# Bounding the number of outstanding embedding-row gathers on the Pool queue

A Trainium2 kernel in raw Bass, reviewed for correctness before it was run.

## The reference

~~~python
import numpy as np
import jax
import jax.numpy as jnp
def _softmax(x, axis=-1):
    return jax.nn.softmax(x, axis=axis)
def _gelu(x):
    return jax.nn.gelu(x, approximate=True)
def _silu(x):
    return jax.nn.silu(x)
def _sigmoid(x):
    return jax.nn.sigmoid(x)
def _layernorm(x, axis=-1, eps=1e-05):
    m = jnp.mean(x, axis=axis, keepdims=True)
    v = jnp.var(x, axis=axis, keepdims=True)
    return (x - m) / jnp.sqrt(v + eps)
def _scatter_add(tgt, idx, src, axis=0):
    return tgt.at[idx].add(src)
def _segment_sum(src, seg, n):
    return jax.ops.segment_sum(src, seg, n)
kernel_name = 'mk_dlrm_tower_d1_rec_r8_ea4f64'
def setup_inputs(seed: int=0):
    np.random.seed(seed)
    _w = jnp.asarray
    def _rec_inputs():
        import jax
        import jax.numpy as jnp
        _tk = jax.random.key(seed)
        dense_ctx = jax.random.normal(jax.random.fold_in(_tk, 190), (1024, 16), jnp.float32)
        ids = jnp.stack([jax.random.randint(jax.random.fold_in(_tk, 200 + f), (1024,), 0, v, jnp.int32) for f, v in enumerate([1000, 12500, 125000, 12500, 125000, 1250, 1000, 1000, 1250, 125000, 1000, 12500, 125000, 125000, 1000, 1250, 125000, 12500, 125000, 12500, 1000, 12500, 125000, 125000, 125000, 1000, 125000, 1000, 1250, 1000, 125000, 12500])], axis=1)
        tbl_0 = 0.05 * jax.random.normal(jax.random.fold_in(_tk, 500 + 0), (1000, 16), jnp.float32)
        tbl_1 = 0.05 * jax.random.normal(jax.random.fold_in(_tk, 500 + 1), (12500, 16), jnp.float32)
        tbl_2 = 0.05 * jax.random.normal(jax.random.fold_in(_tk, 500 + 2), (125000, 16), jnp.float32)
        tbl_3 = 0.05 * jax.random.normal(jax.random.fold_in(_tk, 500 + 3), (12500, 16), jnp.float32)
        tbl_4 = 0.05 * jax.random.normal(jax.random.fold_in(_tk, 500 + 4), (125000, 16), jnp.float32)
        tbl_5 = 0.05 * jax.random.normal(jax.random.fold_in(_tk, 500 + 5), (1250, 16), jnp.float32)
        tbl_6 = 0.05 * jax.random.normal(jax.random.fold_in(_tk, 500 + 6), (1000, 16), jnp.float32)
        tbl_7 = 0.05 * jax.random.normal(jax.random.fold_in(_tk, 500 + 7), (1000, 16), jnp.float32)
        tbl_8 = 0.05 * jax.random.normal(jax.random.fold_in(_tk, 500 + 8), (1250, 16), jnp.float32)
        tbl_9 = 0.05 * jax.random.normal(jax.random.fold_in(_tk, 500 + 9), (125000, 16), jnp.float32)
        tbl_10 = 0.05 * jax.random.normal(jax.random.fold_in(_tk, 500 + 10), (1000, 16), jnp.float32)
        tbl_11 = 0.05 * jax.random.normal(jax.random.fold_in(_tk, 500 + 11), (12500, 16), jnp.float32)
        tbl_12 = 0.05 * jax.random.normal(jax.random.fold_in(_tk, 500 + 12), (125000, 16), jnp.float32)
        tbl_13 = 0.05 * jax.random.normal(jax.random.fold_in(_tk, 500 + 13), (125000, 16), jnp.float32)
        tbl_14 = 0.05 * jax.random.normal(jax.random.fold_in(_tk, 500 + 14), (1000, 16), jnp.float32)
        tbl_15 = 0.05 * jax.random.normal(jax.random.fold_in(_tk, 500 + 15), (1250, 16), jnp.float32)
        tbl_16 = 0.05 * jax.random.normal(jax.random.fold_in(_tk, 500 + 16), (125000, 16), jnp.float32)
        tbl_17 = 0.05 * jax.random.normal(jax.random.fold_in(_tk, 500 + 17), (12500, 16), jnp.float32)
        tbl_18 = 0.05 * jax.random.normal(jax.random.fold_in(_tk, 500 + 18), (125000, 16), jnp.float32)
        tbl_19 = 0.05 * jax.random.normal(jax.random.fold_in(_tk, 500 + 19), (12500, 16), jnp.float32)
        tbl_20 = 0.05 * jax.random.normal(jax.random.fold_in(_tk, 500 + 20), (1000, 16), jnp.float32)
        tbl_21 = 0.05 * jax.random.normal(jax.random.fold_in(_tk, 500 + 21), (12500, 16), jnp.float32)
        tbl_22 = 0.05 * jax.random.normal(jax.random.fold_in(_tk, 500 + 22), (125000, 16), jnp.float32)
        tbl_23 = 0.05 * jax.random.normal(jax.random.fold_in(_tk, 500 + 23), (125000, 16), jnp.float32)
        tbl_24 = 0.05 * jax.random.normal(jax.random.fold_in(_tk, 500 + 24), (125000, 16), jnp.float32)
        tbl_25 = 0.05 * jax.random.normal(jax.random.fold_in(_tk, 500 + 25), (1000, 16), jnp.float32)
        tbl_26 = 0.05 * jax.random.normal(jax.random.fold_in(_tk, 500 + 26), (125000, 16), jnp.float32)
        tbl_27 = 0.05 * jax.random.normal(jax.random.fold_in(_tk, 500 + 27), (1000, 16), jnp.float32)
        tbl_28 = 0.05 * jax.random.normal(jax.random.fold_in(_tk, 500 + 28), (1250, 16), jnp.float32)
        tbl_29 = 0.05 * jax.random.normal(jax.random.fold_in(_tk, 500 + 29), (1000, 16), jnp.float32)
        tbl_30 = 0.05 * jax.random.normal(jax.random.fold_in(_tk, 500 + 30), (125000, 16), jnp.float32)
        tbl_31 = 0.05 * jax.random.normal(jax.random.fold_in(_tk, 500 + 31), (12500, 16), jnp.float32)
        _rk = jax.random.fold_in(_tk, 7)
        W_top1 = 0.0693375 * jax.random.normal(jax.random.fold_in(_tk, 801), (208, 512), jnp.float32)
        W_top2 = 0.0441942 * jax.random.normal(jax.random.fold_in(_tk, 802), (512, 256), jnp.float32)
        W_top3 = 0.0625 * jax.random.normal(jax.random.fold_in(_tk, 803), (256, 1), jnp.float32)
        b_top1 = jnp.zeros((512,), jnp.float32)
        b_top2 = jnp.zeros((256,), jnp.float32)
        return (dense_ctx, ids, tbl_0, tbl_1, tbl_2, tbl_3, tbl_4, tbl_5, tbl_6, tbl_7, tbl_8, tbl_9, tbl_10, tbl_11, tbl_12, tbl_13, tbl_14, tbl_15, tbl_16, tbl_17, tbl_18, tbl_19, tbl_20, tbl_21, tbl_22, tbl_23, tbl_24, tbl_25, tbl_26, tbl_27, tbl_28, tbl_29, tbl_30, tbl_31, W_top1, b_top1, W_top2, b_top2, W_top3)
    dense_ctx, ids, tbl_0, tbl_1, tbl_2, tbl_3, tbl_4, tbl_5, tbl_6, tbl_7, tbl_8, tbl_9, tbl_10, tbl_11, tbl_12, tbl_13, tbl_14, tbl_15, tbl_16, tbl_17, tbl_18, tbl_19, tbl_20, tbl_21, tbl_22, tbl_23, tbl_24, tbl_25, tbl_26, tbl_27, tbl_28, tbl_29, tbl_30, tbl_31, W_top1, b_top1, W_top2, b_top2, W_top3 = _rec_inputs()
    def _L0_rec_setup():
        import jax, jax.numpy as jnp
        import numpy as np
        B, M, D = (2048, 32, 16)
        LAYERS = [64, 64, 64]
        key = jax.random.key(seed)
        ks = jax.random.split(key, 4)
        inp = {'embeddings': jax.random.normal(ks[0], (B, M, D), dtype=jnp.float32)}
        hk_1 = M
        for i, hk in enumerate(LAYERS):
            scale = (2.0 / (M * hk_1 + hk)) ** 0.5
            inp[f'W{i}'] = jax.random.normal(ks[i + 1], (M, hk_1, hk), dtype=jnp.float32) * scale
            hk_1 = hk
        return inp
    _L0_rec_all = _L0_rec_setup()
    _L0_rec_in = {k: v for k, v in _L0_rec_all.items() if k in ('W0', 'W1', 'W2')}
    del _L0_rec_all
    return {'dense_ctx': dense_ctx, 'ids': ids, 'tbl_0': tbl_0, 'tbl_1': tbl_1, 'tbl_2': tbl_2, 'tbl_3': tbl_3, 'tbl_4': tbl_4, 'tbl_5': tbl_5, 'tbl_6': tbl_6, 'tbl_7': tbl_7, 'tbl_8': tbl_8, 'tbl_9': tbl_9, 'tbl_10': tbl_10, 'tbl_11': tbl_11, 'tbl_12': tbl_12, 'tbl_13': tbl_13, 'tbl_14': tbl_14, 'tbl_15': tbl_15, 'tbl_16': tbl_16, 'tbl_17': tbl_17, 'tbl_18': tbl_18, 'tbl_19': tbl_19, 'tbl_20': tbl_20, 'tbl_21': tbl_21, 'tbl_22': tbl_22, 'tbl_23': tbl_23, 'tbl_24': tbl_24, 'tbl_25': tbl_25, 'tbl_26': tbl_26, 'tbl_27': tbl_27, 'tbl_28': tbl_28, 'tbl_29': tbl_29, 'tbl_30': tbl_30, 'tbl_31': tbl_31, 'W_top1': W_top1, 'b_top1': b_top1, 'W_top2': W_top2, 'b_top2': b_top2, 'W_top3': W_top3, 'L0_rec_W0': _L0_rec_in['W0'], 'L0_rec_W1': _L0_rec_in['W1'], 'L0_rec_W2': _L0_rec_in['W2']}
def reference(dense_ctx, ids, tbl_0, tbl_1, tbl_2, tbl_3, tbl_4, tbl_5, tbl_6, tbl_7, tbl_8, tbl_9, tbl_10, tbl_11, tbl_12, tbl_13, tbl_14, tbl_15, tbl_16, tbl_17, tbl_18, tbl_19, tbl_20, tbl_21, tbl_22, tbl_23, tbl_24, tbl_25, tbl_26, tbl_27, tbl_28, tbl_29, tbl_30, tbl_31, W_top1, b_top1, W_top2, b_top2, W_top3, L0_rec_W0, L0_rec_W1, L0_rec_W2):
    import jax
    import jax.numpy as jnp
    def _L0_rec_ref(embeddings, W0, W1, W2):
        import jax, jax.numpy as jnp
        import numpy as np
        B, M, D = (2048, 32, 16)
        LAYERS = [64, 64, 64]
        x0 = embeddings
        xk = x0
        outs = []
        for W in (W0, W1, W2):
            xk = jax.nn.relu(jnp.einsum('bmd,bhd,mhk->bkd', x0, xk, W))
            outs.append(jnp.sum(xk, axis=2))
        return jnp.concatenate(outs, axis=1)
    e = jnp.stack([tbl_0[ids[:, 0]], tbl_1[ids[:, 1]], tbl_2[ids[:, 2]], tbl_3[ids[:, 3]], tbl_4[ids[:, 4]], tbl_5[ids[:, 5]], tbl_6[ids[:, 6]], tbl_7[ids[:, 7]], tbl_8[ids[:, 8]], tbl_9[ids[:, 9]], tbl_10[ids[:, 10]], tbl_11[ids[:, 11]], tbl_12[ids[:, 12]], tbl_13[ids[:, 13]], tbl_14[ids[:, 14]], tbl_15[ids[:, 15]], tbl_16[ids[:, 16]], tbl_17[ids[:, 17]], tbl_18[ids[:, 18]], tbl_19[ids[:, 19]], tbl_20[ids[:, 20]], tbl_21[ids[:, 21]], tbl_22[ids[:, 22]], tbl_23[ids[:, 23]], tbl_24[ids[:, 24]], tbl_25[ids[:, 25]], tbl_26[ids[:, 26]], tbl_27[ids[:, 27]], tbl_28[ids[:, 28]], tbl_29[ids[:, 29]], tbl_30[ids[:, 30]], tbl_31[ids[:, 31]]], axis=1)
    z = _L0_rec_ref(e, L0_rec_W0, L0_rec_W1, L0_rec_W2)
    z = z.reshape(z.shape[0], -1)
    h = jnp.concatenate([z, dense_ctx], axis=1)
    h = jnp.maximum(h @ W_top1 + b_top1, 0.0)
    h = jnp.maximum(h @ W_top2 + b_top2, 0.0)
    y = h @ W_top3
    return y
_drawn_inputs = setup_inputs
def setup_inputs(seed=0):
    import zlib
    import numpy as np
    out = dict(_drawn_inputs(seed))
    spreads = {'b_top1': (0.0, 2.0), 'b_top2': (0.0, 0.8)}
    factors = {'tbl_0': 8.0,
     'tbl_1': 8.0,
     'tbl_2': 8.0,
     'tbl_3': 8.0,
     'tbl_4': 8.0,
     'tbl_5': 8.0,
     'tbl_6': 8.0,
     'tbl_7': 8.0,
     'tbl_8': 8.0,
     'tbl_9': 8.0,
     'tbl_10': 8.0,
     'tbl_11': 8.0,
     'tbl_12': 8.0,
     'tbl_13': 8.0,
     'tbl_14': 8.0,
     'tbl_15': 8.0,
     'tbl_16': 8.0,
     'tbl_17': 8.0,
     'tbl_18': 8.0,
     'tbl_19': 8.0,
     'tbl_20': 8.0,
     'tbl_21': 8.0,
     'tbl_22': 8.0,
     'tbl_23': 8.0,
     'tbl_24': 8.0,
     'tbl_25': 8.0,
     'tbl_26': 8.0,
     'tbl_27': 8.0,
     'tbl_28': 8.0,
     'tbl_29': 8.0,
     'tbl_30': 8.0,
     'tbl_31': 8.0,
     'L0_rec_W0': 3.639,
     'L0_rec_W1': 8.0,
     'L0_rec_W2': 8.0,
     'dense_ctx': 7.584}
    for name, (base, spread) in spreads.items():
        noise = np.random.default_rng([zlib.crc32(name.encode()), seed]).standard_normal(out[name].shape)
        drawn = base * np.exp(spread * noise) if base else spread * noise
        out[name] = jnp.asarray(drawn.astype(out[name].dtype))
    for name, factor in factors.items():
        out[name] = (out[name] * factor).astype(out[name].dtype)
    return out
~~~

## The kernel before

This version passed the check below.

~~~python
from contextlib import ExitStack
import concourse.bass as bass
from concourse import mybir
F32 = mybir.dt.float32
I32 = mybir.dt.int32
U32 = mybir.dt.uint32
ALU = mybir.AluOpType
RELU = mybir.ActivationFunctionType.Relu
SQUARE = mybir.ActivationFunctionType.Square
AX_X = mybir.AxisListType.X
B, M, D = 1024, 32, 16
K = 64
Q = 4
CHUNK = 512
PAIR = 2 * CHUNK
NP = B * D // PAIR
BP = PAIR // D
BC = CHUNK // D
GPP = BP // Q
T = M // Q
ST = 4
XT = 2
QB = 2
RING = 4
POOL_RING = 2
M_BUFS = 3
POOL_FROM = 3
F1, F2 = 512, 256
NCTX = 16
SLOTS = [(1, 0)]
for _p in range(1, NP):
    SLOTS += [(1, _p), (2, _p - 1)]
SLOTS += [(2, NP - 1)]
NS = len(SLOTS)
SLOT_OF = {s: i for i, s in enumerate(SLOTS)}
def v0_units(i):
    return 3 if i >= POOL_FROM else 4
UNIT_BASE = [0]
for _i in range(NS):
    UNIT_BASE.append(UNIT_BASE[-1] + v0_units(_i) + 4)
SUMS_AT = [(3, 5), (4, 6)] + [(0, 3)] * NS
POOL_SEQ = [("x", 2)]
for _i in range(POOL_FROM, NS):
    POOL_SEQ.append(("u", _i))
    if SLOTS[_i][0] == 1 and SLOTS[_i][1] + 1 < NP:
        POOL_SEQ.append(("x", SLOTS[_i][1] + 1))
POOL_AT = {s: i for i, s in enumerate(POOL_SEQ)}
def build(nc, ids, limits, tables, wa, wb, wd, sel, selt, w1, w2, wt1, bt1, wt2, bt2, wt3, dense, out):
    ctx = ExitStack()
    with ctx:
        def sb(name, shape, dt=F32):
            return ctx.enter_context(nc.sbuf_tensor(name, shape, dt))
        def pb(name, shape):
            return ctx.enter_context(nc.psum_tensor(name, shape, F32))
        def sem(name):
            return ctx.enter_context(nc.semaphore(name))
        x0_dram = nc.dram_tensor("x0_scratch", [NP, 2 * M, PAIR], F32).ap()
        ids_sb = sb("ids_sb", [128, NP * GPP], I32)
        lim_sb = sb("lim_sb", [128, 2])
        rows_sb = sb("rows_sb", [128, NP * GPP], U32)
        gath = [sb(f"gath{i}", [128, GPP, D]) for i in range(2)]
        x0c = [sb(f"x0c{i}", [2 * M, CHUNK]) for i in range(2)]
        x_rep = sb("x_rep", [128, PAIR])
        x_rot = sb("x_rot", [128, XT, PAIR])
        xsq = sb("xsq", [2 * M, CHUNK])
        sums_sq = sb("sums_sq", [128, QB, PAIR])
        m_rep = sb("m_rep", [128, M_BUFS * T, PAIR])
        wa_sb = sb("wa_sb", [128, ST, K])
        wb_sb = sb("wb_sb", [128, ST, K])
        w0_sb = sb("w0_sb", [128, ST, K])
        wd_sb = sb("wd_sb", [2 * M, K])
        wdiag_sb = sb("wdiag_sb", [2 * M, K])
        sel_sb = sb("sel_sb", [2 * M, QB, 128])
        selt_sb = sb("selt_sb", [128, QB, 2 * M])
        w_sb = [None, sb("w1_sb", [128, 2, T, K]), sb("w2_sb", [128, 2, T, K])]
        b1_sb = sb("b1_sb", [128, F1 // 128])
        b2_sb = sb("b2_sb", [128, F2 // 128])
        wt3_sb = sb("wt3_sb", [128, F2 // 128])
        state = [sb(f"state{l}", [128, CHUNK]) for l in range(3)]
        z_sb = [sb(f"z{l}_sb", [128, NP, BC]) for l in range(3)]
        xb = [sb(f"xb{i}", [128, PAIR]) for i in range(2)]
        prod = sb("prod", [128, RING, 2, PAIR])
        prod_pool = sb("prod_pool", [128, POOL_RING, 2, PAIR])
        spare = (NP - 3) % M_BUFS * T
        z01 = m_rep[:, spare, :]
        z2c = m_rep[0:K + NCTX, spare + 1, :]
        wt2_sb = m_rep[:, spare + 2, :].rearrange("p (c f) -> p c f", f=F2)
        wt1a = m_rep[:, spare + 3, 0:F1]
        wt1b = m_rep[0:K + NCTX, spare + 3, F1:2 * F1]
        h1 = prod[:, 0:2, :, :].rearrange("p a b c -> p (a b) c")
        h2 = prod[:, 2, :, :]
        y_sb = prod[0:1, 3, 0, :]
        rep = [pb(f"rep{v}", [128, PAIR]) for v in range(2)]
        acc1 = pb("acc1", [128, CHUNK])
        acc2 = pb("acc2", [128, CHUNK])
        pair_sum = pb("pair_sum", [128, PAIR])
        acc0 = pair_sum[:, 0:CHUNK]
        acc_of = [acc0, acc1, acc2]
        top = [rep[0][:, 0:CHUNK], rep[0][:, CHUNK:PAIR], rep[1][:, 0:CHUNK], rep[1][:, CHUNK:PAIR]]
        ids_in = sem("ids_in")
        w0_in = sem("w0_in")
        w1_in = sem("w1_in")
        w2_in = sem("w2_in")
        top_in = sem("top_in")
        rows_ready = sem("rows_ready")
        w0_summed = sem("w0_summed")
        w0_ready = sem("w0_ready")
        diag_summed = sem("diag_summed")
        diag_ready = sem("diag_ready")
        gathered = [sem(f"gathered{i}") for i in range(2)]
        x0_stored = sem("x0_stored")
        x0c_in = [sem(f"x0c_in{i}") for i in range(2)]
        x_in = sem("x_in")
        m_in = [[sem(f"m_in{i}_{j}") for j in range(T // 2)] for i in range(M_BUFS)]
        sums_ready = sem("sums_ready")
        sq_ready = sem("sq_ready")
        sq_used = sem("sq_used")
        xsq_ready = sem("xsq_ready")
        first_x = sem("first_x")
        first_rep = sem("first_rep")
        l0_done = sem("l0_done")
        rep0_ready = sem("rep0_ready")
        rep1_ready = sem("rep1_ready")
        xb_ready = sem("xb_ready")
        unit_ready = sem("unit_ready")
        unit_used = sem("unit_used")
        pool_ready = sem("pool_ready")
        pool_used = sem("pool_used")
        state_ready = [sem(f"state_ready{l}") for l in range(3)]
        z_ready = [sem(f"z_ready{l}") for l in range(3)]
        z_in = [sem(f"z_in{i}") for i in range(2)]
        top_ready = sem("top_ready")
        top_read = sem("top_read")
        y_ready = sem("y_ready")
        out_done = sem("out_done")
        def after(eng, s, count):
            if count > 0:
                eng.wait_ge(s, count)
        def m_tiles(p, t, n):
            first = p % M_BUFS * T + t
            return m_rep[:, first:first + n, :]
        def m_loaded(eng, p, j):
            eng.wait_ge(m_in[p % M_BUFS][j], 16 * Q * (p // M_BUFS + 1))
        def x_multiplied(eng, p):
            if p < 2:
                eng.wait_ge(first_x, p + 1)
            else:
                eng.wait_ge(pool_ready, POOL_AT[("x", p)] + 1)
        def slot_read(eng, i):
            eng.wait_ge(unit_ready, UNIT_BASE[i + 1])
            if i >= POOL_FROM:
                eng.wait_ge(pool_ready, POOL_AT[("u", i)] + 1)
        block = ctx.enter_context(nc.Block())
        @block.sync
        def _(sp):
            sp.dma_start(ids_sb[:, :], ids).then_inc(ids_in, 16)
            sp.dma_start(lim_sb[:, :], limits).then_inc(ids_in, 16)
            for p in range(NP):
                sp.wait_ge(gathered[p % 2], 16 * GPP * (p // 2 + 1))
                dst = x0_dram[p].rearrange("(again m) c -> again (m c)", again=2).rearrange("again (r c) -> r again c", c=PAIR // Q)
                src = gath[p % 2][:, :, :].rearrange("r g d -> r (g d)")
                sp.dma_start(dst, src[:, None, :].to_broadcast([128, 2, PAIR // Q])).then_inc(x0_stored, 16)
                sp.wait_ge(x0_stored, 16 * (p + 1))
                after(sp, l0_done, p - 1)
                for a in range(2):
                    sp.dma_start(x0c[p % 2][M * a:M * a + M, :],
                                 x0_dram[p, 0:M, CHUNK * a:CHUNK * a + CHUNK]).then_inc(x0c_in[p % 2], 16)
                if p > 0:
                    x_multiplied(sp, p - 1)
                rows = x0_dram[p, 0:1, :]
                src = bass.AP(rows.tensor, rows.offset, [[PAIR, M], [0, Q], [1, PAIR]])
                sp.dma_start(x_rep[:, :], src).then_inc(x_in, 16)
                for t in range(XT):
                    rows = x0_dram[p, 1 + Q * t:2 + Q * t, :]
                    src = bass.AP(rows.tensor, rows.offset, [[PAIR, M], [PAIR, Q], [1, PAIR]])
                    sp.dma_start(x_rot[:, t, :], src).then_inc(x_in, 16)
                if p >= M_BUFS:
                    slot_read(sp, SLOT_OF[(2, p - M_BUFS)])
                for j in range(T // 2):
                    for q in range(Q):
                        m = T * q + 2 * j
                        rows = x0_dram[p, m:m + 1, :]
                        src = bass.AP(rows.tensor, rows.offset, [[0, M], [1, 2 * PAIR]])
                        dst = m_tiles(p, 2 * j, 2)[M * q:M * q + M]
                        sp.dma_start(dst, src).then_inc(m_in[p % M_BUFS][j], 16)
            slot_read(sp, SLOT_OF[(2, NP - 3)])
            for src, dst in ((wt1[0:2 * K, :], wt1a), (wt1[2 * K:3 * K + NCTX, :], wt1b), (wt2, wt2_sb), (wt3, wt3_sb[:, :]),
                             (bt1, b1_sb[:, :]), (bt2, b2_sb[:, :]), (dense, z2c[K:K + NCTX, :])):
                sp.dma_start(dst, src).then_inc(top_in, 16)
            for half in range(2):
                ps = slice(NP // 2 * half, NP // 2 * half + NP // 2)
                for l, dst in ((0, z01[0:K, :]), (1, z01[K:2 * K, :]), (2, z2c[0:K, :])):
                    sp.wait_ge(z_ready[l], ps.stop)
                    v = dst.rearrange("k (p a b) -> k p a b", a=2, b=BC)
                    for a in range(2):
                        sp.dma_start(v[:, ps, a, :], z_sb[l][K * a:K * a + K, ps, :]).then_inc(z_in[half], 16)
            sp.wait_ge(y_ready, Q)
            sp.dma_start(out.rearrange("b one -> one b"), y_sb).then_inc(out_done, 16)
            sp.wait_ge(out_done, 16)
        @block.gpsimd
        def _(pool):
            def gather(first, count):
                for n in range(first, min(first + count, NP * GPP)):
                    p, g = n // GPP, n % GPP
                    if g == 0:
                        after(pool, x0_stored, 16 * (p - 1))
                    pool.indirect_dma_start(
                        out=gath[p % 2][:, g, :], out_offset=None, in_=tables,
                        in_offset=bass.IndirectOffsetOnAxis(ap=rows_sb[:, n:n + 1], axis=0),
                    ).then_inc(gathered[p % 2], 16)
            def product(at, in0, in1):
                if at < POOL_RING:
                    pool.wait_ge(l0_done, at + 1)
                else:
                    pool.wait_ge(pool_used, at - POOL_RING + 1)
                nc.gpsimd.tensor_tensor(prod_pool[:, at % POOL_RING], in0, in1[:, None, :].to_broadcast([128, 2, PAIR]),
                                        ALU.mult).then_inc(pool_ready, 1)
            def layer0_product(p):
                pool.wait_ge(x_in, 16 * (1 + XT) * (p + 1))
                product(POOL_AT[("x", p)], x_rot[:, :, :], x_rep)
            def unit(i):
                l, p = SLOTS[i]
                m_loaded(pool, p, T // 2 - 1)
                pool.wait_ge(xb_ready, i - POOL_FROM + 1)
                product(POOL_AT[("u", i)], m_tiles(p, T - 2, 2), xb[i % 2])
            pool.wait_ge(rows_ready, 1)
            gather(0, 56)
            layer0_product(2)
            gather(56, 16)
            ahead = 72
            for i in range(POOL_FROM, NS):
                l, p = SLOTS[i]
                if l == 1:
                    unit(i)
                    gather(ahead, 4)
                    if p + 1 < NP:
                        layer0_product(p + 1)
                    gather(ahead + 4, 2)
                    ahead += 6
                else:
                    gather(ahead, 5)
                    unit(i)
                    gather(ahead + 5, 5)
                    ahead += 10
        @block.vector
        def _(dve):
            dve.wait_ge(ids_in, 32)
            nc.vector.tensor_scalar(rows_sb[:, :], ids_sb[:, :], lim_sb[:, 0:1], lim_sb[:, 1:2],
                                    ALU.min, ALU.add).then_inc(rows_ready, 1)
            dve.wait_ge(w0_in, 5 * 16)
            nc.vector.tensor_tensor(w0_sb[:, 0:XT, :], wa_sb[:, 0:XT, :], wb_sb[:, 0:XT, :], ALU.add)
            nc.vector.tensor_tensor(wa_sb[:, XT:ST, :], wa_sb[:, XT:ST, :], wb_sb[:, XT:ST, :], ALU.add).then_inc(w0_summed, 1)
            dve.wait_ge(w0_summed, 1)
            nc.vector.tensor_scalar(w0_sb[:, XT:ST, :], wa_sb[:, XT:ST, :], 0.5, None, ALU.mult).then_inc(w0_ready, 1)
            dve.wait_ge(diag_summed, 1)
            nc.vector.tensor_tensor(wdiag_sb[:, :], wd_sb[:, :], acc1[0:2 * M, 0:K], ALU.subtract).then_inc(diag_ready, 1)
            def first_layer0(p):
                dve.wait_ge(x_in, 16 * (1 + XT) * (p + 1))
                nc.vector.tensor_tensor(prod_pool[:, p], x_rot[:, :, :], x_rep[:, None, :].to_broadcast([128, XT, PAIR]),
                                        ALU.mult).then_inc(first_x, 1)
            def unit(number, in0, in1):
                after(dve, unit_used, number - RING + 1)
                nc.vector.tensor_tensor(prod[:, number % RING], in0, in1[:, None, :].to_broadcast([128, 2, PAIR]),
                                        ALU.mult).then_inc(unit_ready, 1)
            def sum_d(l, p):
                dve.wait_ge(state_ready[l], p + 1)
                nc.vector.tensor_reduce(out=z_sb[l][:, p, :], in_=state[l][:, :].rearrange("k (b d) -> k b d", d=D),
                                        op=ALU.add, axis=AX_X).then_inc(z_ready[l], 1)
            first_layer0(0)
            dve.wait_ge(state_ready[0], 1)
            for v in range(2):
                for q in range(Q):
                    last = nc.vector.tensor_copy(rep[v][M * q:M * q + M, CHUNK:PAIR], state[0][K + M * v:K + M * v + M, :])
                last.then_inc(first_rep, 1)
            for i, (l, p) in enumerate(SLOTS):
                base, nv = UNIT_BASE[i], v0_units(i)
                if i >= POOL_FROM:
                    dve.wait_ge(xb_ready, i - POOL_FROM + 1)
                else:
                    dve.wait_ge(rep0_ready, i + 1)
                if i == 0:
                    dve.wait_ge(first_rep, 1)
                for u in range(nv):
                    m_loaded(dve, p, u)
                    unit(base + u, m_tiles(p, 2 * u, 2), rep[0])
                    if u == 1 and l == 1 and p < 2:
                        sum_d(0, p)
                    if u == 1 and l == 1 and p > 0:
                        sum_d(1, p - 1)
                dve.wait_ge(rep1_ready, i + 1)
                if i == 0:
                    dve.wait_ge(first_rep, 2)
                for u in range(T // 2):
                    m_loaded(dve, p, u)
                    unit(base + nv + u, m_tiles(p, 2 * u, 2), rep[1])
                    if i == 0 and u == 0:
                        first_layer0(1)
                    if u == 0 and l == 2 and p + 2 < NP:
                        sum_d(0, p + 2)
                    if u == 1 and l == 2 and p > 0:
                        sum_d(2, p - 1)
                    if u == 1 and i == NS - 1:
                        sum_d(1, NP - 1)
            sum_d(2, NP - 1)
            dve.wait_ge(top_ready, 2 * (F1 + F2) // 128 + 1)
            for j in range(2, Q):
                nc.vector.tensor_copy(y_sb[:, B // Q * j:B // Q * j + B // Q],
                                      top[0][M * j:M * j + 1, 0:B // Q]).then_inc(y_ready, 1)
        @block.scalar
        def _(act):
            for src, dst, signal in ((wa, wa_sb[:, :, :], w0_in), (wb, wb_sb[:, :, :], w0_in), (wd, wd_sb[:, :], w0_in),
                                     (selt, selt_sb[:, :, :], w0_in), (sel, sel_sb[:, :, :], w0_in),
                                     (w1, w_sb[1][:, :, :, :], w1_in), (w2, w_sb[2][:, :, :, :], w2_in)):
                act.dma_start(dst, src).then_inc(signal, 16)
            def relu_state(l, p):
                after(act, z_ready[l], p)
                if l < 2 and p > 0:
                    act.wait_ge(rep1_ready, SLOT_OF[(l + 1, p - 1)] + 1)
                nc.scalar.activation(state[l][:, :], acc_of[l][:, :], RELU).then_inc(state_ready[l], 1)
            def relu_slot(i):
                act.wait_ge(unit_used, UNIT_BASE[i + 1])
                if i >= POOL_FROM:
                    act.wait_ge(pool_used, POOL_AT[("u", i)] + 1)
                relu_state(*SLOTS[i])
            def relu0(p):
                act.wait_ge(l0_done, p + 1)
                relu_state(0, p)
            def square_x(p):
                act.wait_ge(x0c_in[p % 2], 32 * (p // 2 + 1))
                after(act, l0_done, p)
                nc.scalar.activation(xsq[:, :], x0c[p % 2][:, :], SQUARE).then_inc(xsq_ready, 1)
            def square(p, t):
                act.wait_ge(sums_ready, QB * p + t + 1)
                after(act, sq_used, p)
                nc.scalar.activation(sums_sq[:, t, :], pair_sum[:, :], SQUARE).then_inc(sq_ready, 1)
            def replicate(i, v, chunks=2):
                l, p = SLOTS[i]
                act.wait_ge(state_ready[l - 1], p + 1)
                for a in range(chunks):
                    for q in range(Q):
                        last = nc.scalar.copy(rep[v][M * q:M * q + M, CHUNK * a:CHUNK * a + CHUNK],
                                              state[l - 1][K * a + M * v:K * a + M * v + M, :])
                last.then_inc(rep1_ready if v else rep0_ready, 1)
            def copy_xb(i):
                if i < POOL_FROM:
                    return
                act.wait_ge(rep0_ready, i + 1)
                if i - 2 >= POOL_FROM:
                    act.wait_ge(pool_ready, POOL_AT[("u", i - 2)] + 1)
                nc.scalar.copy(xb[i % 2][:, :], rep[0][:, :]).then_inc(xb_ready, 1)
            square_x(0)
            square(0, 0)
            square(0, 1)
            relu0(0)
            replicate(0, 0, 1)
            replicate(0, 1, 1)
            for i, (l, p) in enumerate(SLOTS):
                nxt = p + 1 if l == 1 and p + 1 < NP else None
                if i > 0:
                    act.wait_ge(unit_ready, UNIT_BASE[i])
                    replicate(i, 1)
                if i == 0:
                    square_x(1)
                    square(1, 0)
                    square(1, 1)
                    relu0(1)
                elif i > 1 and nxt is not None:
                    square_x(nxt)
                    square(nxt, 0)
                if l == 2 and p + 2 < NP:
                    relu0(p + 2)
                at_once = 0 < i < NS - 1 and SLOTS[i + 1] == (2, SLOTS[i - 1][1])
                if at_once:
                    relu_slot(i - 1)
                if i + 1 < NS:
                    act.wait_ge(unit_ready, UNIT_BASE[i] + v0_units(i))
                    replicate(i + 1, 0)
                    copy_xb(i + 1)
                if i == 1:
                    square_x(nxt)
                    square(nxt, 0)
                    square(nxt, 1)
                elif i > 1 and nxt is not None:
                    square(nxt, 1)
                if i > 0 and not at_once:
                    relu_slot(i - 1)
            relu_slot(NS - 1)
            act.wait_ge(top_in, 7 * 16)
            g = 0
            for half in range(2):
                for mt in range(F1 // 128):
                    act.wait_ge(top_ready, g + 1)
                    nc.scalar.activation(h1[:, mt, CHUNK * half:CHUNK * half + CHUNK], top[g % 4], RELU,
                                         bias=b1_sb[:, mt:mt + 1]).then_inc(top_read, 1)
                    g += 1
            for half in range(2):
                for mt in range(F2 // 128):
                    act.wait_ge(top_ready, g + 1)
                    nc.scalar.activation(h2[:, mt, CHUNK * half:CHUNK * half + CHUNK], top[g % 4], RELU,
                                         bias=b2_sb[:, mt:mt + 1]).then_inc(top_read, 1)
                    g += 1
            act.wait_ge(top_ready, g + 1)
            for j in range(2):
                nc.scalar.copy(y_sb[:, B // Q * j:B // Q * j + B // Q],
                               top[0][M * j:M * j + 1, 0:B // Q]).then_inc(y_ready, 1)
        @block.tensor
        def _(pe):
            def pair_sums(p, t):
                n = QB * p + t
                pe.wait_ge(x0c_in[p % 2], 32 * (p // 2 + 1))
                if t == 0:
                    after(pe, state_ready[0], p)
                else:
                    pe.wait_ge(sq_ready, n)
                for a in range(2):
                    last = nc.tensor.matmul(pair_sum[:, CHUNK * a:CHUNK * a + CHUNK], sel_sb[M * a:M * a + M, t, :],
                                            x0c[p % 2][M * a:M * a + M, :], start=True, stop=True)
                last.then_inc(sums_ready, 1)
            def layer0(p):
                pe.wait_ge(sq_ready, QB * p + QB)
                for t in range(QB):
                    for a in range(2):
                        last = nc.tensor.matmul(acc0[K * a:K * a + K, :], w0_sb[:, XT + t, :],
                                                sums_sq[:, t, CHUNK * a:CHUNK * a + CHUNK], start=t == 0, stop=False)
                last.then_inc(sq_used, 1)
                x_multiplied(pe, p)
                at = p if p < 2 else POOL_AT[("x", p)] % POOL_RING
                for t in range(XT):
                    for a in range(2):
                        last = nc.tensor.matmul(acc0[K * a:K * a + K, :], w0_sb[:, t, :],
                                                prod_pool[:, at, t, CHUNK * a:CHUNK * a + CHUNK], start=False, stop=False)
                if p >= 2:
                    last.then_inc(pool_used, 1)
                pe.wait_ge(xsq_ready, p + 1)
                for a in range(2):
                    last = nc.tensor.matmul(acc0[K * a:K * a + K, :], wdiag_sb[M * a:M * a + M, :],
                                            xsq[M * a:M * a + M, :], start=False, stop=True)
                last.then_inc(l0_done, 1)
            def unit(acc, src, ws, start, stop, used):
                for k, w in enumerate(ws):
                    for a in range(2):
                        last = nc.tensor.matmul(acc[K * a:K * a + K, :], w, src[:, k, CHUNK * a:CHUNK * a + CHUNK],
                                                start=start and k == 0, stop=stop and k == 1)
                last.then_inc(used, 1)
            pe.wait_ge(w0_ready, 1)
            for t in range(QB):
                last = nc.tensor.matmul(acc1[0:2 * M, 0:K], selt_sb[:, t, :], w0_sb[:, XT + t, :], start=t == 0, stop=t == QB - 1)
            last.then_inc(diag_summed, 1)
            pair_sums(0, 0)
            pair_sums(0, 1)
            pe.wait_ge(diag_ready, 1)
            layer0(0)
            pe.wait_ge(w1_in, 16)
            pe.wait_ge(w2_in, 16)
            for i, (l, p) in enumerate(SLOTS):
                base, nv = UNIT_BASE[i], v0_units(i)
                acc, w = acc_of[l], w_sb[l]
                pooled = i >= POOL_FROM
                after(pe, state_ready[l], p)
                for n in range(nv + 4):
                    pe.wait_ge(unit_ready, base + n + 1)
                    v, u = (0, n) if n < nv else (1, n - nv)
                    unit(acc, prod[:, (base + n) % RING], [w[:, v, 2 * u + k, :] for k in range(2)],
                         n == 0, not pooled and n == nv + 3, unit_used)
                    if l == 1 and p + 1 < NP and n in SUMS_AT[i]:
                        pair_sums(p + 1, SUMS_AT[i].index(n))
                    if i == 0 and n == 6:
                        layer0(1)
                if pooled:
                    at = POOL_AT[("u", i)]
                    pe.wait_ge(pool_ready, at + 1)
                    unit(acc, prod_pool[:, at % POOL_RING], [w[:, 0, T - 2 + k, :] for k in range(2)], False, True, pool_used)
                if i > 0 and l == 1 and p + 1 < NP:
                    layer0(p + 1)
            pe.wait_ge(top_in, 7 * 16)
            g = 0
            for half in range(2):
                pe.wait_ge(z_in[half], 6 * 16)
                cols = slice(CHUNK * half, CHUNK * half + CHUNK)
                for mt in range(F1 // 128):
                    f = slice(128 * mt, 128 * mt + 128)
                    after(pe, top_read, g - 3)
                    nc.tensor.matmul(top[g % 4], wt1a[:, f], z01[:, cols], start=True, stop=False)
                    nc.tensor.matmul(top[g % 4], wt1b[:, f], z2c[:, cols], start=False, stop=True).then_inc(top_ready, 1)
                    g += 1
            for half in range(2):
                cols = slice(CHUNK * half, CHUNK * half + CHUNK)
                for mt in range(F2 // 128):
                    pe.wait_ge(top_read, max(g - 3, (half + 1) * (F1 // 128)))
                    for kt in range(F1 // 128):
                        last = nc.tensor.matmul(top[g % 4], wt2_sb[:, kt, 128 * mt:128 * mt + 128], h1[:, kt, cols],
                                                start=kt == 0, stop=kt == F1 // 128 - 1)
                    last.then_inc(top_ready, 1)
                    g += 1
            pe.wait_ge(top_read, g)
            for kt in range(F2 // 128):
                for j in range(Q):
                    last = nc.tensor.matmul(top[0][M * j:M * j + 1, 0:B // Q], wt3_sb[:, kt:kt + 1],
                                            h2[:, kt, B // Q * j:B // Q * j + B // Q],
                                            start=kt == 0, stop=kt == F2 // 128 - 1)
            last.then_inc(top_ready, 1)
def kernel(**inputs):
    import numpy as np
    import concourse.bacc as bacc
    from concourse.bass_utils import run_bass_kernel_spmd
    nc = bacc.Bacc("TRN2", target_bir_lowering=False, num_devices=1)
    tbls = [np.asarray(inputs[f"tbl_{f}"]) for f in range(M)]
    sizes = np.array([t.shape[0] for t in tbls])
    firsts = np.concatenate([[0], np.cumsum(sizes)[:-1]])
    w0 = np.asarray(inputs["L0_rec_W0"])
    k = np.arange(1, M // 2 + 1).reshape(ST, 1, Q) + np.zeros((1, M, 1), int)
    m = np.arange(M).reshape(1, M, 1) + np.zeros((ST, 1, Q), int)
    pm, ph = m.ravel(), (m + k).ravel() % M
    twice = (k.ravel() < M // 2).astype(np.float32)[:, None]
    def by_pair(a):
        return a.reshape(ST, 128, K).transpose(1, 0, 2)
    sel = np.zeros((M, ST * 128), np.float32)
    sel[pm, np.arange(ST * 128)] = 1
    sel[ph, np.arange(ST * 128)] = 1
    sel = sel.reshape(M, ST, 128)[:, XT:]
    def by_tile(w):
        return np.asarray(w).reshape(Q, T, 2, M, K).transpose(0, 3, 2, 1, 4).reshape(128, 2, T, K)
    def by_column(v, n):
        return np.asarray(v).reshape(n, 128).T
    ids = np.asarray(inputs["ids"]).reshape(NP, Q, GPP, M).transpose(3, 1, 0, 2).reshape(128, -1)
    args = {
        "ids": ids,
        "limits": np.repeat(np.stack([sizes - 1, firsts], 1).astype(np.float32), Q, axis=0),
        "tables": np.concatenate(tbls, axis=0),
        "wa": by_pair(w0[pm, ph]),
        "wb": by_pair(np.where(twice, w0[ph, pm], np.zeros_like(w0[ph, pm]))),
        "wd": np.tile(w0[np.arange(M), np.arange(M)], (2, 1)),
        "sel": np.tile(sel, (2, 1, 1)),
        "selt": np.tile(sel.transpose(2, 1, 0), (1, 1, 2)),
        "w1": by_tile(inputs["L0_rec_W1"]),
        "w2": by_tile(inputs["L0_rec_W2"]),
        "wt1": np.asarray(inputs["W_top1"]),
        "bt1": by_column(inputs["b_top1"], F1 // 128),
        "wt2": np.asarray(inputs["W_top2"]).reshape(F1 // 128, 128, F2).transpose(1, 0, 2),
        "bt2": by_column(inputs["b_top2"], F2 // 128),
        "wt3": by_column(inputs["W_top3"], F2 // 128),
        "dense": np.asarray(inputs["dense_ctx"]).T,
    }
    arrays, aps = {}, []
    for name, a in args.items():
        a = np.ascontiguousarray(a)
        arrays[f"in_{name}"] = a
        aps.append(nc.dram_tensor(f"in_{name}", a.shape, mybir.dt.from_np(a.dtype), kind="ExternalInput").ap())
    aps.append(nc.dram_tensor("out_y", (B, 1), F32, kind="ExternalOutput").ap())
    build(nc, *aps)
    r = run_bass_kernel_spmd(nc, [arrays], core_ids=[0])
    return r.results[0]["out_y"]
~~~

## The change

The change limits how many indirect row gathers the Pool engine keeps outstanding. Before issuing gather `n`, Pool waits until gather `n - IN_FLIGHT` has landed, so at most twelve are queued at a time. It reuses the two `gathered` semaphores, computing the count each should have reached from the pair index, its parity and the gather's position in the pair. Consumers of the gathered rows keep their existing waits.

~~~diff
--- before.py
+++ after.py
@@ -24,8 +24,9 @@
 RING = 4
 POOL_RING = 2
 M_BUFS = 3
 POOL_FROM = 3
+IN_FLIGHT = 12
 F1, F2 = 512, 256
 NCTX = 16
 SLOTS = [(1, 0)]
 for _p in range(1, NP):
@@ -203,8 +204,11 @@
                 for n in range(first, min(first + count, NP * GPP)):
                     p, g = n // GPP, n % GPP
                     if g == 0:
                         after(pool, x0_stored, 16 * (p - 1))
+                    if n >= IN_FLIGHT:
+                        landed = n - IN_FLIGHT
+                        pool.wait_ge(gathered[landed // GPP % 2], 16 * (landed // GPP // 2 * GPP + landed % GPP + 1))
                     pool.indirect_dma_start(
                         out=gath[p % 2][:, g, :], out_offset=None, in_=tables,
                         in_offset=bass.IndirectOffsetOnAxis(ap=rows_sb[:, n:n + 1], axis=0),
                     ).then_inc(gathered[p % 2], 16)
~~~

## The check

The check is the build for the chip, then a run in the instruction-level simulator with its race detector on. The run must end, and the outputs must be finite and agree with the reference within bounds. The ways it can end:

A. it passes
B. a data race: two accesses to the same memory (SBUF, PSUM or DRAM) that nothing orders, a PSUM bank conflict among them
C. a semaphore race: a wait that different increments can meet, or an increment or clear that is not ordered with a wait and can change what the wait sees
D. deadlock or hang: instructions wait on each other for ever, whether the build finds the cycle, the simulator stops, or the run times out
E. NaN or inf turns up in an output or on the way
F. wrong values: finite, but they differ from the reference by more than the check allows
G. a read of memory that was never written or still holds another tile's data, or an access out of bounds
H. the build refuses the kernel: no space, an operand or instruction that the hardware rules do not allow, or a check of the builder such as low-precision accumulation
I. the chip stops the program with an error

## The review, before the run

**Constants.** NP = 16 and GPP = 16, so there are 256 gathers. Pair `p` increments `gathered[p % 2]` by 16 per gather, 256 per pair.

**New wait, arithmetic.** For `landed = n - 12`, the target is `16 * (landed // GPP // 2 * GPP + landed % GPP + 1)`. For `landed = 16` (pair 1, g = 0) it is `gathered[1] >= 16`. For `landed = 32` (pair 2, g = 0) it is `gathered[0] >= 272`. These equal the total through that gather on that parity, so the count is right if gathers finish in issue order.

**New wait, ordering.** Nothing orders those completions. At `n = 12`, Pool waits for `gathered[0] >= 16` while gathers 0 to 11 are all outstanding on `gathered[0]`, with up to 192 increments on the way. Gather 5 can meet the wait in place of gather 0, and so can a mixture of engines from several gathers. The Trainium skill's "DMA: Bandwidth & Descriptors" says that a DMA's sixteen increments come from engines finishing independently, and that an intermediate value on a semaphore shared by in-flight DMAs does not say which one landed. One Pool queue does not repair this.

The problem recurs. At `n = 26` the target is 240 for gather 14, but gather 15 is already issued on the same semaphore. Only waits with `landed % 16 == 15` ask for everything issued on that parity, for example `n = 27` at 256; pair 2 starts at `n = 32`. That is 15 such waits out of 244; most of the other 229 can be met by different increments.

**How the previous version avoided it.** Its only wait on this semaphore was `sp.wait_ge(gathered[p % 2], 16 * GPP * (p // 2 + 1))`, a full count. Pair `p + 2` cannot increment it early: its first gather waits `after(pool, x0_stored, 16 * (p - 1))` in its own numbering, which means store `p` is complete. The other DMA semaphores follow the same discipline:
- `m_in` is split per buffer and per `j`.
- `x0c_in` is split by parity.
- `z_in` is split per half.
- `top_in` is waited at all seven transfers.
- `x_in` is gated by `x_multiplied`.

The new lines alone break this rule.

**Data hazards.** `gath` is read only after SP's full-count wait, and rewritten only after `x0_stored`. Neither line changed, so an early pass of the new wait corrupts nothing. It only weakens the limit of twelve. Values should be correct, with no NaN and no unwritten read.

**Deadlock.** Each awaited gather was issued earlier by Pool and depends on nothing later. If all land, the target is reached. Waits at pair boundaries (`n = 32`: `x0_stored >= 16`, then `gathered[1] >= 80`) are satisfiable, since gathers 16 to 31 are already issued. Pool stalls may delay `unit` and `layer0_product`, but they create no cycle.

**Pool products.** `pool_ready` and `pool_used` counts are unchanged. `prod_pool` reuse is still ordered by `l0_done` and `pool_used`. Intermediate waits on `unit_ready` and `pool_ready` are sound because one compute engine supplies each in program order.

**PSUM, shapes, space, numerics.** No tile, bank, operand or matmul flag changed. The `rows_sb` offsets and the clamp against `limits` are untouched. No semaphore is added, and the extra waits are ordinary Pool instructions.

**Least trusted place.** `pool.wait_ge(gathered[landed // GPP % 2], ...)` is a partial count on a semaphore shared by up to sixteen unordered DMAs. It should be reported at the first such wait, `n = 12`, inside `gather(0, 56)`. The remaining doubt is whether the detector treats gathers from one queue as completing in order, in which case the kernel passes. A sound form would give each in-flight slot its own semaphore, or wait only at full counts.

Chances: A 0.15, B 0.02, C 0.78, D 0.02, E 0.00, F 0.01, G 0.01, H 0.01, I 0.00.

Forecast: C.

## The result

The version failed with a semaphore race.

~~~text
SemaphoreRace: Pool (I-563) waits for semaphore $110 gathered0 >= 16, which can be met by Pool (I-527) (incremented it to 16) and also by Pool (I-560) (incremented it to 192): on hardware the wait may pass after either.
~~~

## The repair

A later version passed the same check. Against the failing version:

~~~diff
--- before.py
+++ after.py
@@ -25,7 +25,7 @@
 POOL_RING = 2
 M_BUFS = 3
 POOL_FROM = 3
-IN_FLIGHT = 12
+HG = GPP // 2
 F1, F2 = 512, 256
 NCTX = 16
 SLOTS = [(1, 0)]
@@ -108,7 +108,7 @@
         w0_ready = sem("w0_ready")
         diag_summed = sem("diag_summed")
         diag_ready = sem("diag_ready")
-        gathered = [sem(f"gathered{i}") for i in range(2)]
+        gathered = [[sem(f"gathered{i}_{h}") for h in range(2)] for i in range(2)]
         x0_stored = sem("x0_stored")
         x0c_in = [sem(f"x0c_in{i}") for i in range(2)]
         x_in = sem("x_in")
@@ -140,6 +140,8 @@
         def m_tiles(p, t, n):
             first = p % M_BUFS * T + t
             return m_rep[:, first:first + n, :]
+        def half_landed(eng, p, h):
+            eng.wait_ge(gathered[p % 2][h], 16 * HG * (p // 2 + 1))
         def m_loaded(eng, p, j):
             eng.wait_ge(m_in[p % M_BUFS][j], 16 * Q * (p // M_BUFS + 1))
         def x_multiplied(eng, p):
@@ -157,7 +159,8 @@
             sp.dma_start(ids_sb[:, :], ids).then_inc(ids_in, 16)
             sp.dma_start(lim_sb[:, :], limits).then_inc(ids_in, 16)
             for p in range(NP):
-                sp.wait_ge(gathered[p % 2], 16 * GPP * (p // 2 + 1))
+                for h in range(2):
+                    half_landed(sp, p, h)
                 dst = x0_dram[p].rearrange("(again m) c -> again (m c)", again=2).rearrange("again (r c) -> r again c", c=PAIR // Q)
                 src = gath[p % 2][:, :, :].rearrange("r g d -> r (g d)")
                 sp.dma_start(dst, src[:, None, :].to_broadcast([128, 2, PAIR // Q])).then_inc(x0_stored, 16)
@@ -205,13 +208,14 @@
                     p, g = n // GPP, n % GPP
                     if g == 0:
                         after(pool, x0_stored, 16 * (p - 1))
-                    if n >= IN_FLIGHT:
-                        landed = n - IN_FLIGHT
-                        pool.wait_ge(gathered[landed // GPP % 2], 16 * (landed // GPP // 2 * GPP + landed % GPP + 1))
+                    if g == 0 or g == HG:
+                        h = n // HG - 2
+                        if h >= 0:
+                            half_landed(pool, h // 2, h % 2)
                     pool.indirect_dma_start(
                         out=gath[p % 2][:, g, :], out_offset=None, in_=tables,
                         in_offset=bass.IndirectOffsetOnAxis(ap=rows_sb[:, n:n + 1], axis=0),
-                    ).then_inc(gathered[p % 2], 16)
+                    ).then_inc(gathered[p % 2][g // HG], 16)
             def product(at, in0, in1):
                 if at < POOL_RING:
                     pool.wait_ge(l0_done, at + 1)
~~~

## Why

The fault is in the lines that were added to `gather`:

`landed = n - IN_FLIGHT`
`pool.wait_ge(gathered[landed // GPP % 2], 16 * (landed // GPP // 2 * GPP + landed % GPP + 1))`

The target counts every gather on that parity up to and including gather `landed`. By the time Pool reaches the wait, it has usually issued later gathers that increment the same semaphore.

The first such wait comes before gather 12. With `IN_FLIGHT = 12` and `GPP = 16`, `landed` is 0 and the target is 16. Gathers 0 to 11 all belong to pair 0, so all of them carry `.then_inc(gathered[p % 2], 16)` on `gathered[0]`. No earlier line waits on that semaphore from Pool.

The tool's numbers fit this. The increment that brought the count to 16 is the first one, so I-527 is gather 0. The increment that brought it to 192 is the twelfth, since 192 = 12 × 16, so I-560 is gather 11. The wait was written to mean that gather 0 has landed, but any of the twelve can meet it, as can a mixture of their per-engine increments.

By the same reading, most of the later waits are alike; those where `landed % GPP` is 15 are not. There the target equals everything issued so far on that parity. That gives 15 such waits of 244. The tool reported only the first wait, so the others rest on the code.

The repair changes two things that work together.

- `gathered = [[sem(f"gathered{i}_{h}") for h in range(2)] for i in range(2)]` gives each half pair of eight gathers its own semaphore, and `.then_inc(gathered[p % 2][g // HG], 16)` sends the increments there.
- Pool now waits only at `if g == 0 or g == HG:`, for the half that is two halves back, at the full count `16 * HG * (p // 2 + 1)`.

Number the halves `k = n // HG`. Half `k` shares its semaphore with half `k - 4`. Before it issues half `k`, Pool waits for half `k - 2`. For example, before gather 16 it waits for `gathered[0][0] >= 128`. Only gathers 0 to 7 have incremented that semaphore by then, because its next user is gather 32. Half `k - 6` was waited for before half `k - 4` began. So at each wait the target equals everything ever issued on the semaphore, and nothing but completion of all of it can meet the wait.

SP's loop `for h in range(2): half_landed(sp, p, h)` is what the split requires. It is still a full-count wait. Pair `p + 2` still cannot increment early, because its first gather waits for `x0_stored`, which SP signals after its own waits.

This is a cure, not a silencing: each wait now means what it says. The limit is not the same, however. Two halves may be outstanding, so it is 16 gathers instead of 12. The helper `half_landed` is only packaging; the constant `HG` sets the group size, and with it the limit.

The evidence does not settle whether a limit of exactly twelve would pass with one semaphore per in-flight slot (not run). It also does not show whether a tighter limit was needed. The version before, in which the `x0_stored` wait already kept at most two pairs (32 gathers) outstanding, passed the same check.

## On a chip

The wait itself could pass early on a chip: the Trainium skill's "DMA: Bandwidth & Descriptors" says that with DMAs in flight on one semaphore, an intermediate count does not tell which has landed. By the code the outputs should still be right, because `gath` is read only after SP's full-count wait and rewritten only after `x0_stored`, so what breaks is the promise that gather `landed` has finished. Whether the extra outstanding gathers would do harm is not shown, and no chip run is shown.

## The review in hindsight

The forecast was right, and so were the cause and the place. The deciding step was to count what was already outstanding on the semaphore when the wait is reached: "At `n = 12`, Pool waits for `gathered[0] >= 16` while gathers 0 to 11 are all outstanding on `gathered[0]`, with up to 192 increments on the way." The tool's message carries the same 16 and 192.

The review did not stop when the target arithmetic came out correct; it went on to ask whether other increments could reach that target. It also separated the false meaning of the wait from the data, which SP's full-count wait still protects.

The doubt it left open, whether gathers from one queue count as completing in order, was answered by the message: the checker does not assume so. Both of its suggested forms, separate semaphores and full counts, appear in the repair, though per half and not per slot.

## What to carry to other kernels

When a throttle or a "wait for the one twelve back" is added to a stream of DMAs, list every DMA, from any engine, that can be issued on that semaphore before the wait passes. If nothing orders their completions and the target is less than their sum, a later DMA can meet it, even when all come from one queue. Group the DMAs so that each group has its own semaphore, wait only for a group's full count, and do not reuse the semaphore until the engine that issues the next group is ordered after that full count. A correct running total is not enough.
